# A change to a kernel

A Trainium2 kernel in raw Bass. Each change is traced through the code before it is run; then its result is given, and at the end why.

## The inputs

From the reference program:

~~~python
kernel_name = 'mk_macaron_d1_jaxref_r4_948a5a'
_drawn_inputs = setup_inputs
def setup_inputs(seed: int=0):
    np.random.seed(seed)
    _w = jnp.asarray
    def _L0_attn_setup():
        import jax, jax.numpy as jnp
        import numpy as np
        B, T, D, K = (4, 512, 512, 4)
        LN_EPS = 1e-05
        def _gated_scan(lam, z):
            b, t, d = z.shape
            k = lam.shape[0]
            a = jnp.broadcast_to(lam.astype(z.dtype), (b, t, d, k))
            zb = jnp.broadcast_to(z[..., None], (b, t, d, k))
            def combine(c1, c2):
                a1, b1 = c1
                a2, b2 = c2
                return (a1 * a2, b2 + a2 * b1)
            _, m = jax.lax.associative_scan(combine, (a, zb), axis=1)
            return m
        key = jax.random.key(seed)
        k_x, k_w = jax.random.split(key, 2)
        x = jax.random.normal(k_x, (B, T, D), dtype=jnp.float32)
        W = jax.random.normal(k_w, (D, D), dtype=jnp.float32) / np.sqrt(D)
        lam0 = jnp.asarray([0.999, 0.99, 0.9, 0.999], dtype=jnp.float32)
        lam_logit = jnp.log(lam0 / (1.0 - lam0))
        eta = jnp.asarray([1.0, 1.0, 1.0, 0.1], dtype=jnp.float32)
        gamma = jnp.ones((D,), dtype=jnp.float32)
        beta = jnp.zeros((D,), dtype=jnp.float32)
        return {'x': x, 'W': W, 'lam_logit': lam_logit, 'eta': eta, 'gamma': gamma, 'beta': beta}
    _L0_attn_in = _L0_attn_setup()
    def _L0_ffn_setup():
        import jax, jax.numpy as jnp
        import numpy as np
        DIM_IN = 512
        DIM_HIDDEN = 2048
        key = jax.random.key(seed)
        k_x, k_g, k_u, k_d = jax.random.split(key, 4)
        s_in = 1.0 / np.sqrt(DIM_IN)
        s_hid = 1.0 / np.sqrt(DIM_HIDDEN)
        x = jax.random.normal(k_x, (4, 512, DIM_IN), dtype=jnp.float32)
        w_gate = jax.random.uniform(k_g, (DIM_HIDDEN, DIM_IN), jnp.float32, -s_in, s_in)
        w_up = jax.random.uniform(k_u, (DIM_HIDDEN, DIM_IN), jnp.float32, -s_in, s_in)
        w_down = jax.random.uniform(k_d, (DIM_IN, DIM_HIDDEN), jnp.float32, -s_hid, s_hid)
        return {'x': x, 'w_gate': w_gate, 'w_up': w_up, 'w_down': w_down}
    _L0_ffn_in = _L0_ffn_setup()
    _d = {'L0_attn_x': _L0_attn_in['x'], 'L0_attn_W': _L0_attn_in['W'], 'L0_attn_lam_logit': _L0_attn_in['lam_logit'], 'L0_attn_eta': _L0_attn_in['eta'], 'L0_attn_gamma': _L0_attn_in['gamma'], 'L0_attn_beta': _L0_attn_in['beta'], 'L0_ffn_w_gate': _L0_ffn_in['w_gate'], 'L0_ffn_w_up': _L0_ffn_in['w_up'], 'L0_ffn_w_down': _L0_ffn_in['w_down']}
    _x0 = _d['L0_attn_x']
    _d['L0_attn_x'] = jax.random.normal(jax.random.fold_in(jax.random.key(seed), 1), (4, 512, 512), dtype=_x0.dtype)
    del _x0
    return _d
def setup_inputs(seed=0):
    import zlib
    import numpy as np
    out = dict(_drawn_inputs(seed))
    spreads = {'L0_attn_gamma': (1.0, 0.2), 'L0_attn_beta': (0.0, 0.1)}
    factors = {}
    for name, (base, spread) in spreads.items():
        noise = np.random.default_rng([zlib.crc32(name.encode()), seed]).standard_normal(out[name].shape)
        drawn = base * np.exp(spread * noise) if base else spread * noise
        out[name] = jnp.asarray(drawn.astype(out[name].dtype))
    for name, factor in factors.items():
        out[name] = (out[name] * factor).astype(out[name].dtype)
    return out
~~~

## The kernel

This version passes the check below. Parts that the changes do not touch are left out, as marked.

~~~python
from contextlib import ExitStack
import concourse.bass as bass
from concourse import mybir
F32 = mybir.dt.float32
F32R = mybir.dt.float32r
ALU = mybir.AluOpType
ACT = mybir.ActivationFunctionType
P = 128
EPS = 1e-5
S2, A11, S3, A12, S1, A22, S4 = range(7)
B11, B21, T2, T3, T1, T4, B22 = range(7)
def macaron_kernel(nc, x_in, w_ffn_in, w_scan_in, lam_logit_in, eta_in, gamma_in, beta_in, out):
    tiles, tokens, D = x_in.shape
    HT = w_ffn_in.shape[0]
    K = lam_logit_in.shape[0]
    DT = D // P
    ST = tokens // P
    W = DT * P
# ... lines 19 to 23 left out
    assert tokens == 512 and D == 512 and DT == ST == 4 and HT == 16 and tiles == 4 and K == 4
    with ExitStack() as ctx:
        def sb(name, shape, dt=F32):
            return ctx.enter_context(nc.sbuf_tensor(name, shape, dt))
        def sem(name):
            return ctx.enter_context(nc.semaphore(name))
        xt = sb("xt", [P, 7, 2, 2, tokens], F32R)
        zx = sb("zx", [P, 2, DT, tokens], F32R)
        hid1 = sb("hid1", [P, HT, tokens])
        hid0 = sb("hid0", [P, 2, 2, tokens], F32R)
# ... lines 34 to 39 stand in the diff
        gb = sb("gb", [P, 2, D])
        zw = sb("zw", [P, 2, W], F32R)
        ident = sb("ident", [P, P])
        lam = sb("lam", [P, K])
        lam_tmp = sb("lam_tmp", [P, 2, K])
        eta = sb("eta", [P, K])
# ... lines 46 to 55 left out
        post_mv = sb("post_mv", [P, 2, 2])
        post_ve = sb("post_ve", [P, 2])
        post_rstd = sb("post_rstd", [P, 2])
        gamma, beta = gb[:, 0, :], gb[:, 1, :]
        dn_raw = gb
        stage = [h_t[:, :, :].rearrange("p j (a n) -> p (j a) n", a=2),
                 x_tok[:, 12:16, :].rearrange("p j (a n) -> p (j a) n", a=2),
                 x_tok[:, 8:12, :].rearrange("p j (a n) -> p (j a) n", a=2)]
# ... lines 64 to 67 left out
        def made(k):
            return k - 1
        def upto(g):
            return g - 1
# ... lines 72 to 77 stand in the diff
        ps_d = [bank(f"ps_d{q}") for q in range(ST)]
        aux = bank("aux")
        d1_ps = [ps_a, ps_b, ps_c, aux]
        first_turn_ps = [ps_d[0], ps_d[1], ps_d[2], ps_d[3], ps_a, ps_b, ps_d[2], ps_d[3]]
        def by_tile(ps):
            return ps[:, :].rearrange("p (c n) -> p c n", c=DT)
# ... lines 84 to 90 left out
            return first_turn_ps[r] if k == 0 else ps_d[r % 4]
# ... lines 92 to 98 stand in the diff
            return hid1[:, 13 + si, :] if si < 2 else tmp[:, 4, :]
# ... lines 100 to 132 left out
        eta_arrived = sem("eta_arrived")
# ... lines 134 to 138 left out
        zw_stored = sem("zw_stored")
        items_stored = [sem(f"items_stored{u}") for u in range(2)]
        gua_loaded = [sem(f"gua_loaded{u}") for u in range(2)]
# ... lines 142 to 147 stand in the diff
        sums_ready = sem("sums_ready")
# ... lines 149 to 156 left out
        d_done = sem("d_done")
# ... lines 158 to 164 stand in the diff
        row_shifted = sem("row_shifted")
# ... lines 166 to 168 left out
        silu11, silu12, silu21, silu22 = sem("silu11"), sem("silu12"), sem("silu21"), sem("silu22")
# ... lines 170 to 175 stand in the diff
        dn_hi = sem("dn_hi")
# ... lines 177 to 182 left out
        zlo_ready = sem("zlo_ready")
        xlo_ready = sem("xlo_ready")
        gua_lo, gub_lo = sem("gua_lo"), sem("gub_lo")
# ... lines 186 to 191 left out
        row_x_ready = sem("row_x_ready")
        shift_ready = sem("shift_ready")
        raw_lo = sem("raw_lo")
        first_lo = sem("first_lo")
# ... lines 196 to 203 stand in the diff
            if n > 0:
                eng.wait_ge(semaphore, n)
# ... lines 206 to 209 left out
        def _(sp):
            x_v = x_in.rearrange("b (s p) d -> b p s d", p=P)
            out_v = out.rearrange("b (s p) d -> b p s d", p=P)
            def load_x_unit(r):
                sp.dma_start(x_tok[:, r, :], x_v[r // ST, :, r % ST, :]).then_inc(x_unit[r], 16)
            def load_stage(k):
# ... lines 216 to 222 left out
                elif k > 4:
                    last = 16 if k == 17 else k - 2
                    sp.wait_ge(gua_lo, made(last))
                    sp.wait_ge(gub_lo, made(last))
# ... lines 227 to 247 left out
            def keep_item(k, item):
                if item < 4:
                    sp.wait_ge(gua_lo, made(k))
                else:
                    sp.wait_ge(gub_lo, made(k))
# ... lines 253 to 257 left out
            def keep_zw(j):
                sp.wait_ge(zw_lo, j + 1)
                sp.dma_start(zw_kept[j], zw[:, :, :].bitcast(F32)).then_inc(zw_stored, 16)
# ... lines 261 to 268 left out
            def fetch_dn(n):
                if n >= 32 * PH:
# ... lines 271 to 281 stand in the diff
                sp.dma_start(out_v[b], x_tok[:, b * ST:(b + 1) * ST, :]).then_inc(out_stored, 16)
# ... lines 283 to 319 left out
            sp.dma_start(x_tok[:, 12:16, :], x_v[3]).then_inc(x_late[1], 16)
# ... lines 321 to 327 left out
            for n in range(18, 35):
# ... lines 329 to 333 left out
                if n == 29:
                    sp.dma_start(gamma, gamma_in.rearrange("(o d) -> o d", o=1).to_broadcast([P, D])
# ... lines 336 to 353 stand in the diff
                        for fetch in (fetch_a, fetch_b):
# ... lines 355 to 362 left out
                    if g + 2 < SETS * PH:
# ... lines 364 to 369 stand in the diff
                if p == 2:
                    sp.wait_ge(y1_added, 4 * p + 4)
                    store_tile(1)
            for q in range(ST):
                sp.wait_ge(y1_added, 4 * (PH - 1) + q + 1)
                sp.dma_start(out_v[3, :, q, :], x_tok[:, 3 * ST + q, :]).then_inc(out_stored, 16)
            sp.wait_ge(out_stored, 16 * 13)
        @block.scalar
        def _(act):
            def copy_p1(g):
# ... lines 380 to 389 left out
                act.copy(p1s(si), chain_bank(si)[:, :]).then_inc(p1_copied, 1)
# ... lines 391 to 455 left out
            def raw_hi_even(u):
                act.wait_ge(even_arrived[u], 16)
                act.copy(gu[:, u, A11:A12 + 1:2, 0, :], stage[u][:, 2:6:2, :]).then_inc(raw_hi, 1)
            def raw_hi_odd(u):
                act.wait_ge(odd_arrived[u], 16)
                act.copy(a21_part(u, 0), stage[u][:, 0, :]).then_inc(raw_hi, 1)
                act.copy(gu[:, u, A22, 0, :], stage[u][:, 6, :]).then_inc(raw_hi, 1)
# ... lines 463 to 466 left out
            def first_silu(name):
                act.wait_ge(plain_done, {"11": 1, "21": 2, "12": 5, "22": 6}[name])
                ps = {"11": ps_a, "21": ps_b, "12": ps_c, "22": aux}[name]
                done = {"11": silu11, "21": silu21, "12": silu12, "22": silu22}[name]
                act.activation(first_sg(name), ps[:, :], ACT.Silu).then_inc(done, 1)
            def dn_hi_of(h):
                act.wait_ge(dn_raw_arrived[h % 2], 16 * (h // 2 + 1))
                wait(act, d_done, h - 2)
                wait(act, dn_stored[h % 3], 16 * (h // 3))
                act.copy(dn[:, h % 3, 0, :], dn_raw[:, h % 2, :]).then_inc(dn_hi, 1)
            def zw_hi_of(j):
# ... lines 478 to 491 stand in the diff
                    act.wait_ge(first_lo, r + 1)
                l, s = r // 4, r % 4
                act.copy(tmp[:, 4 * l:4 * l + 4, s * P:(s + 1) * P], by_tile(turn_bank(k, r))
                         ).then_inc(placed_x, 1)
            def hi_first(r):
                act.wait_ge(turned_x, r + 1)
                act.copy(first_part(r, 0), turn_bank(0, r)[:, :].rearrange("p (o k n) -> p o k n", o=2, k=2)
                         ).then_inc(first_hi, 1)
            def hi_x(k, op):
# ... lines 501 to 508 left out
                act.copy(xt[:, op, 0, :, :], x_raw[op]).then_inc(xhi_ready, 1)
            def d1_hi(p, m):
                wait(act, d_done, 32 * p + 16 + m - 4 + 1 if m >= 4 else 32 * p)
# ... lines 512 to 517 left out
            x_v = x_in.rearrange("b (s p) d -> b p s d", p=P)
# ... lines 519 to 556 left out
            def first_quad(p):
                g, u = SETS * p, SETS * p + 1
                beside = p in (1, 2)
                copy_p1(g)
# ... lines 561 to 579 stand in the diff
            for p in range(PH):
                beside = p in (1, 2)
                if p > 0:
                    first_quad(p)
                for si in range(2, SETS):
# ... lines 585 to 589 left out
                    if up:
# ... lines 591 to 599 stand in the diff
                        silu_of(g, "11")
# ... lines 601 to 606 left out
                    if p == 0:
# ... lines 608 to 615 stand in the diff
                d1_hi(p, 1)
# ... lines 617 to 641 left out
        def _(pool):
# ... lines 643 to 660 left out
            def rstd_post(p, s):
                pool.wait_ge(post_ve_done, 8 * (p - 1) + s + 1)
                pool.tensor_tensor(post_rstd[:, s % 2:s % 2 + 1], post_ve[:, s % 2:s % 2 + 1],
                                   minus_half[:, 0:1], ALU.pow).then_inc(post_rstd_done, 1)
            def add_beta(p, v):
                pool.wait_ge(beta_arrived, 16)
                pool.wait_ge(row_z_ready, 8 * (p - 1) + v + 1)
                x = x_tok[:, 8 * ((p - 1) % 2) + v, :]
                pool.tensor_tensor(x, x, beta, ALU.add).then_inc(xb_done, 1)
            pool.memset(ident[:, :], 0.0).then_inc(const_set, 1)
# ... lines 671 to 685 left out
            sums(17)
# ... lines 687 to 703 stand in the diff
        @block.vector
        def _(dve):
            def c11(g):
# ... lines 707 to 710 left out
                dve.tensor_tensor(dst, p1s(si), p2_bank(si)[:, :], ALU.add).then_inc(c11_done, 1)
            def c22(g):
# ... lines 713 to 716 left out
                dve.tensor_tensor(dst, u3s(si), p5_bank(si)[:, :], ALU.add).then_inc(c22_done, 1)
            def c12(g):
# ... lines 719 to 722 left out
                dve.tensor_tensor(dst, u2s(si), p5_bank(si)[:, :], ALU.add).then_inc(c12_done, 1)
# ... lines 724 to 729 left out
            def gated22(g):
                p, q = g // SETS, g % SETS // 2
                dve.wait_ge(c22_done, upto(g))
                dve.wait_ge(silu22, 8 * p + q + 1)
                dve.tensor_tensor(hid1[:, 2 * q + 1, :], u3s(g % SETS), sg("22"), ALU.mult).then_inc(hid1_done, 1)
# ... lines 735 to 739 left out
            def gated21(g):
                p, q = g // SETS, g % SETS // 2
                dve.wait_ge(silu21, 8 * p + q + 1)
                dve.wait_ge(p4_done, upto(g))
                dve.tensor_tensor(sg("21"), sg("21"), chain_bank(g % SETS)[:, :], ALU.mult
                                  ).then_inc(hid21_done, 1)
# ... lines 746 to 784 left out
            def dn_lo_of(h):
                dve.wait_ge(dn_hi, h + 1)
                dve.tensor_tensor(dn[:, h % 3, 1, :], dn_raw[:, h % 2, :], dn[:, h % 3, 0, :].bitcast(F32),
                                  ALU.subtract).then_inc(dn_lo, 1)
# ... lines 789 to 792 left out
            def stats_x(k, c):
                t0 = 8 * (k % 2)
                for r in (2 * c, 2 * c + 1):
                    if k == 0:
                        dve.wait_ge(x_unit[r], 16)
                    if k == 1:
                        dve.wait_ge(x_late[r // 4], 16)
                    dve.bn_stats(lnx_st[:, r, :], x_tok[:, t0 + r, :])
                dve.drain()
                for r in (2 * c, 2 * c + 1):
                    dve.bn_aggr(lnx_mv[:, r, :], lnx_st[:, r, :]).then_inc(lnx_mv_done, 1)
                dve.wait_ge(lnx_mv_done, 8 * k + 2 * c + 2)
                dve.tensor_scalar(lnx_ve[:, 2 * c:2 * c + 2], lnx_mv[:, 2 * c:2 * c + 2, 1], EPS, None, ALU.add
                                  ).then_inc(lnx_ve_done, 1)
            def norm_x(k, r):
                dve.wait_ge(lnx_rstd_done, 4 * k + r // 2 + 1)
# ... lines 809 to 815 stand in the diff
                dve.wait_ge(first_hi, r + 1)
                dve.tensor_tensor(first_part(r, 1), turn_bank(0, r)[:, :].rearrange("p (o k n) -> p o k n", o=2, k=2),
                                  first_part(r, 0).bitcast(F32), ALU.subtract).then_inc(first_lo, 1)
            def lo_x(k, op):
                dve.wait_ge(xhi_ready, parts(k, op))
                dve.tensor_tensor(xt[:, op, 1, :, :], x_raw[op], xt[:, op, 0, :, :].bitcast(F32), ALU.subtract
                                  ).then_inc(xlo_ready, 1)
            def t_of(k, op):
                if op == T1:
                    dve.wait_ge(placed_x, 8 * k + 8)
                    dve.tensor_tensor(x_raw[T1], b12, x_raw[B11], ALU.subtract).then_inc(t_step, 1)
                if op == T2:
                    dve.wait_ge(t_step, 4 * k + 1)
                    dve.tensor_tensor(x_raw[T2], x_raw[B22], x_raw[T1], ALU.subtract).then_inc(t_step, 1)
                if op == T3:
                    dve.tensor_tensor(x_raw[T3], x_raw[B22], b12, ALU.subtract).then_inc(t_step, 1)
                if op == T4:
                    dve.wait_ge(t_step, 4 * k + 2)
                    dve.tensor_tensor(x_raw[T4], x_raw[B21], x_raw[T2], ALU.subtract).then_inc(t_step, 1)
            def stats_z(p, c):
                t0 = 8 * ((p - 1) % 2)
                for v in (2 * c, 2 * c + 1):
                    if v >= 4:
                        dve.wait_ge(y1_added, 4 * p)
                    else:
                        dve.wait_ge(y0_added, 4 * p)
                    dve.bn_stats(lnx_st[:, v, :], x_tok[:, t0 + v, :])
                dve.drain()
                for v in (2 * c, 2 * c + 1):
                    dve.bn_aggr(lnz_mv[:, v, :], lnx_st[:, v, :]).then_inc(lnz_mv_done, 1)
                dve.wait_ge(lnz_mv_done, 8 * (p - 1) + 2 * c + 2)
                dve.tensor_scalar(lnz_ve[:, 2 * c:2 * c + 2], lnz_mv[:, 2 * c:2 * c + 2, 1], EPS, None, ALU.add
# ... lines 848 to 900 stand in the diff
                dve.wait_ge(post_mv_done, n + 1)
                dve.tensor_scalar(post_ve[:, u:u + 1], post_mv[:, u, 1:2], EPS, None, ALU.add
# ... lines 903 to 910 stand in the diff
                u = s % 2
                x = x_tok[:, 8 * ((p - 1) % 2) + s, :]
# ... lines 913 to 919 stand in the diff
                dve.tensor_tensor(zx[:, 1, m % 4, :], hid1[:, m, :], zx[:, 0, m % 4, :].bitcast(F32),
# ... lines 921 to 926 stand in the diff
                if q < ST - 1:
# ... lines 928 to 964 stand in the diff
                    dn_lo_of(si)
# ... lines 966 to 981 stand in the diff
                c11(g)
                if beside:
                    norm_z(p, 0)
# ... lines 985 to 1005 stand in the diff
                gated12(u)
            def one_set(p, si):
# ... lines 1008 to 1015 left out
                if up:
                    lo0(g, 0)
                    gated22(g)
                    gated21(g)
# ... lines 1020 to 1024 left out
            def window(p):
                k = p + 1
# ... lines 1027 to 1033 stand in the diff
                    stats_x(k, 3)
                d1_lo(p, 2)
                for m in range(16):
                    if m == 0:
                        for q in range(ST):
# ... lines 1039 to 1117 left out
        def _(pe):
            def three(dst, a_hi, a_lo, b_hi, b_lo, start, stop, chained=False):
                pe.matmul(dst, a_hi, b_hi, start=start, stop=False, skip_group_check=chained)
                pe.matmul(dst, a_hi, b_lo, start=False, stop=False, skip_group_check=chained)
                return pe.matmul(dst, a_lo, b_hi, start=False, stop=stop, skip_group_check=chained)
            def six(dst, g, item, op, start):
                for k in range(2):
                    a = slice(k * P, (k + 1) * P)
                    last = three(dst[:, :], gu[:, g % 2, item, 0, a], gu[:, g % 2, item, 1, a],
# ... lines 1127 to 1220 left out
            def down0_end(p, h):
                if h == 0:
                    if p == 0:
                        pe.wait_ge(hid1_done, 2)
# ... lines 1225 to 1231 stand in the diff
                n = 32 * p + 16 + m
# ... lines 1233 to 1235 left out
                for q in range(ST):
                    if m == 0:
# ... lines 1238 to 1243 left out
                        if q == 3 and p in (1, 2):
                            pe.wait_ge(h_free, 8 * p)
                    a = slice(q * P, (q + 1) * P)
                    last = three(d1_ps[q][:, :], zx[:, 0, m % 4, a], zx[:, 1, m % 4, a], dn[:, s, 0, :],
                                 dn[:, s, 1, :], m == 0, m == HT - 1)
                    if m == HT - 1 and q < ST - 1:
                        last.then_inc(d1_last, 1)
                last.then_inc(d_done, 1)
# ... lines 1252 to 1254 left out
            def plain_part(dst, u, row, col, w_part, x_part, c=slice(0, tokens)):
                for j in range(2):
# ... lines 1257 to 1259 left out
                    for k in range(2):
                        last = pe.matmul(dst[:, c], w[:, k * P:(k + 1) * P], x[:, k, c],
# ... lines 1262 to 1264 left out
            def plain_first():
# ... lines 1266 to 1273 left out
                for h, c in enumerate(halves):
                    pe.wait_ge(first_lo, 2 * h + 2)
                    last = plain_part(ps_a, 0, 0, 0, 0, 1, c)
# ... lines 1277 to 1287 left out
            def turn_x(k, r):
                if k == 0 and r >= 4:
                    pe.wait_ge(row_shifted, r - 3)
                else:
                    pe.wait_ge(row_x_ready, 8 * k + r + 1 - (4 if k else 0))
# ... lines 1293 to 1303 left out
                for c in range(DT):
                    last = pe.transpose(ps[:, c * P:(c + 1) * P], row[:, c * P:(c + 1) * P], ident[:, :])
                last.then_inc(turned_x, 1)
            def turn_z(p, v):
                n = 8 * (p - 1)
                pe.wait_ge(row_z_ready, n + v + 1)
                if v == 0:
                    pe.wait_ge(y1_added, 4 * p)
# ... lines 1312 to 1376 stand in the diff
                turn_x(0, r)
# ... lines 1378 to 1402 left out
            def first_quad(p):
                g, u = SETS * p, SETS * p + 1
                beside = p in (1, 2)
# ... lines 1406 to 1421 left out
                if beside:
                    turn_z(p, 3)
# ... lines 1424 to 1427 left out
            for p in range(PH):
                if p > 0:
                    first_quad(p)
                for si in range(2, SETS):
# ... lines 1432 to 1444 stand in the diff
                    down0_begin(p, h)
# ... lines 1446 to 1480 left out
~~~

## The check

Each version is built for the chip and then run in the instruction-level simulator with its race detector on. The run must end, and the outputs must be finite and agree with the reference within bounds. A version can fail by a data race, a semaphore race, a deadlock, NaN or inf, wrong values, a read of memory that it has not written, or a refusal by the build. The simulator fills memory that was never written with NaN and refuses most reads of bytes that still belong to an earlier tile.

## Change 1, to the kernel above

~~~diff
--- before.py
+++ after.py
@@ -34,6 +34,8 @@
         tmp = sb("tmp", [P, 8, tokens])
         gu = sb("gu", [P, 2, 7, 2, HALF], F32R)
         dn = sb("dn", [P, 3, 2, D], F32R)
+        with nc.sbuf_tensor("zw_rows", [P, tiles * ST, D], F32R) as zw_rows:
+            pass
         x_tok = sb("x_tok", [P, tiles * ST, D])
         h_t = sb("h_t", [P, DT, tokens])
         rows = sb("rows", [P, 2, D])
@@ -72,6 +74,7 @@
         gu_kept = nc.dram_tensor("gu_kept", [SETS, P, 7, 2, HALF], F32).ap()
         dn_kept = nc.dram_tensor("dn_kept", [HT, P, 2, D], F32).ap()
         zw_kept = nc.dram_tensor("zw_kept", [DT, P, 2, W], F32).ap()
+        x_kept = nc.dram_tensor("x_kept", [2 * ST, P, D], F32).ap()
         def bank(name):
             return ctx.enter_context(nc.psum_tensor(name, [P, 512], F32))
         ps_a, ps_b, ps_c = bank("ps_a"), bank("ps_b"), bank("ps_c")
@@ -92,7 +95,14 @@
         def turn_z_bank(v):
             return ps_d[3] if v in (1, 3) else aux
         def row_z(v):
-            return rows[:, 1 if v in (1, 3, 5) else 0, :]
+            return zw[:, v % 2, :].bitcast(F32)
+        scan_sum = zw[:, 0, :].bitcast(F32)
+        post_row = zw[:, 1, :].bitcast(F32)
+        def group_rows(p):
+            return 8 * (p % 2)
+        def zw_chunk(p, k, part):
+            r = group_rows(p) + 4 * part
+            return zw_rows[:, r:r + 4, k * P:(k + 1) * P]
         def sg(name):
             return tmp[:, {"11": 0, "12": 1, "21": 2, "22": 3}[name], :]
         def p1s(si):
@@ -142,6 +152,8 @@
         gub_loaded = [sem(f"gub_loaded{u}") for u in range(2)]
         dn_loaded = [sem(f"dn_loaded{u}") for u in range(3)]
         zw_loaded = sem("zw_loaded")
+        x_stored = sem("x_stored")
+        x_back = [sem(f"x_back{b}") for b in range(2)]
         out_stored = sem("out_stored")
         const_set = sem("const_set")
         ident_ready = sem("ident_ready")
@@ -158,7 +170,6 @@
         d1_last = sem("d1_last")
         turned_x = sem("turned_x")
         turned_z = sem("turned_z")
-        turned_h = sem("turned_h")
         z_done = sem("z_done")
         exp_done = sem("exp_done")
         silu_loaded = sem("silu_loaded")
@@ -170,6 +181,7 @@
         hi0_ready = sem("hi0_ready")
         d1hi_ready = sem("d1hi_ready")
         zhi_ready = sem("zhi_ready")
+        placed_z = sem("placed_z")
         placed_x = sem("placed_x")
         xhi_ready = sem("xhi_ready")
         gua_hi, gub_hi = sem("gua_hi"), sem("gub_hi")
@@ -196,8 +208,7 @@
         row_z_ready = sem("row_z_ready")
         t_step = sem("t_step")
         scan_step = sem("scan_step")
-        z_free = sem("z_free")
-        sum_done = sem("sum_done")
+        total_done = sem("total_done")
         h_free = sem("h_free")
         post_done = sem("post_done")
         def wait(eng, semaphore, n):
@@ -271,11 +282,23 @@
                     return
                 sp.wait_ge(d_done, n - 2)
                 sp.dma_start(dn[:, n % 3, :, :].bitcast(F32), dn_kept[n % HT]).then_inc(dn_loaded[n % 3], 16)
-            def fetch_zw(i):
-                if i >= 16:
-                    return
-                wait(sp, z_done, i)
-                sp.dma_start(zw[:, :, :].bitcast(F32), zw_kept[i % DT]).then_inc(zw_loaded, 16)
+            def fetch_zw(p, j):
+                if j == 0 and p == 1:
+                    sp.wait_ge(zw_stored, 16 * DT)
+                if j == 0:
+                    sp.wait_ge(row_x_ready, 8 * p + 4)
+                    if p == 2:
+                        sp.wait_ge(x_stored, 16 * 8)
+                r = group_rows(p) + j
+                sp.dma_start(zw_rows[:, r:r + 5:4, :].bitcast(F32), zw_kept[j]).then_inc(zw_loaded, 16)
+            def keep_x(s):
+                sp.wait_ge(post_done, s + 1)
+                sp.dma_start(x_kept[s], x_tok[:, s, :]).then_inc(x_stored, 16)
+            def load_back(p, b):
+                sp.wait_ge(z_done, 8 * p)
+                r = group_rows(p) + 4 * b
+                rows_from = x_v[2 + b] if p == 1 else x_kept[4 * b:4 * b + 4].rearrange("s p d -> p s d")
+                sp.dma_start(x_tok[:, r:r + 4, :], rows_from).then_inc(x_back[b], 16)
             def store_unit(b, q):
                 sp.dma_start(out_v[b, :, q, :], x_tok[:, b * ST + q, :]).then_inc(out_stored, 16)
             def store_tile(b):
@@ -336,18 +359,18 @@
                                  ).then_inc(gamma_arrived, 16)
                     sp.dma_start(beta, beta_in.rearrange("(o d) -> o d", o=1).to_broadcast([P, D])
                                  ).then_inc(beta_arrived, 16)
-                if n == 31:
-                    sp.wait_ge(zw_stored, 16 * DT)
-                    fetch_zw(0)
             for item in range(7):
                 keep_item(17, item)
             for p in range(1, PH):
                 for si in range(SETS):
                     g = SETS * p + si
                     beside = p in (1, 2)
-                    z = si - 2 if 2 <= si < 6 else si - 6 if 10 <= si < 14 else None
-                    if beside and z is not None:
-                        fetch_zw(8 * (p - 1) + z + 1)
+                    if beside and 3 <= si < 7:
+                        fetch_zw(p, si - 3)
+                    if p == 1 and 10 <= si < 14:
+                        keep_x(si - 10)
+                    if beside and si == 15:
+                        load_back(p, 0)
                     if si == 0:
                         continue
                     if si == 1:
@@ -364,6 +387,10 @@
                         fetch_b(g + 2)
                 for n in range(32 * p + 14, 32 * p + 32):
                     fetch_dn(n + 3)
+                    if p == 1 and 14 <= n - 32 * p < 18:
+                        keep_x(n - 32 * p - 10)
+                    if p in (1, 2) and n == 32 * p + 19:
+                        load_back(p, 1)
                     if p >= 2 and n - 32 * p in (20, 22, 24, 26):
                         sp.wait_ge(y0_added, 4 * p + 4)
                         store_unit(2 * (p - 2), (n - 32 * p - 20) // 2)
@@ -478,14 +505,22 @@
                 act.wait_ge(zw_raw_arrived[j % 2], 16 * (j // 2 + 1))
                 wait(act, zw_stored, 16 * j)
                 act.copy(zw[:, 0, :], rows[:, j % 2, :]).then_inc(zw_hi, 1)
-            def hi_z(p, v):
-                if v == 0:
+            def place_z(p, v):
+                n = 8 * (p - 1)
+                if p == 1 and v == 0:
+                    act.wait_ge(gub_lo, made(17))
+                wait(act, zlo_ready, n if v < 4 else n + 4)
+                act.wait_ge(turned_z, n + v + 1)
+                s = v % 4
+                act.copy(h_t[:, :, s * P:(s + 1) * P], by_tile(turn_z_bank(v))).then_inc(placed_z, 1)
+            def hi_total(p, j):
+                n = 8 * (p - 1)
+                if j == 0:
                     act.wait_ge(d_done, 32 * p)
-                if v == 4:
-                    act.wait_ge(z_done, 8 * (p - 1) + 4)
-                act.wait_ge(turned_z, 8 * (p - 1) + v + 1)
-                s = v % 4
-                act.copy(zx[:, 0, :, s * P:(s + 1) * P], by_tile(turn_z_bank(v))).then_inc(zhi_ready, 1)
+                if j == 4:
+                    act.wait_ge(z_done, n + 4)
+                act.wait_ge(total_done, n + j + 1)
+                act.copy(zx[:, 0, j % 4, :], h_t[:, j % 4, :]).then_inc(zhi_ready, 1)
             def place_x(k, r):
                 act.wait_ge(turned_x, 8 * k + r + 1)
                 if k == 0:
@@ -561,19 +596,19 @@
                 silu_of(g, "11")
                 copy_p1(u)
                 if beside:
-                    hi_z(p, 0)
+                    place_z(p, 0)
                 copy_u2(g)
                 copy_u2(u)
                 if beside:
-                    hi_z(p, 1)
+                    place_z(p, 1)
                 copy_u3(g)
                 copy_u3(u)
                 hi0(u, 0)
                 if beside:
-                    hi_z(p, 2)
+                    place_z(p, 2)
                 silu_of(g, "22")
                 if beside:
-                    hi_z(p, 3)
+                    place_z(p, 3)
                 silu_of(g, "21")
                 hi0(u, 1)
                 silu_of(g, "12")
@@ -591,9 +626,11 @@
                         silu_of(g - 1, "12")
                     elif si > 2:
                         hi0(g - 1, 1)
+                    if beside and si == 7:
+                        place_z(p, 4)
                     copy_u2(g)
-                    if beside and si == 6:
-                        hi_z(p, 4)
+                    if beside and si == 7:
+                        place_z(p, 5)
                     if up:
                         hi0(g, 0)
                     else:
@@ -608,8 +645,16 @@
                         dn_hi_of(si)
                         if 5 <= si < 9:
                             zw_hi_of(si - 5)
-                    if beside and 6 <= si < 9:
-                        hi_z(p, si - 1)
+                    if beside and si == 7:
+                        place_z(p, 6)
+                        place_z(p, 7)
+                    if beside and si in (2, 4, 5, 6):
+                        hi_total(p, (2, 4, 5, 6).index(si))
+                    if beside and si == 11:
+                        for j in (4, 5, 6):
+                            hi_total(p, j)
+                    if beside and si == 12:
+                        hi_total(p, 7)
                 g = SETS * p + SETS - 1
                 d1_hi(p, 0)
                 hi0(g, 1)
@@ -687,17 +732,14 @@
             for p in (1, 2):
                 for c in range(4):
                     rstd_z(p, c)
-                for v in range(6):
+                for v in range(8):
                     add_beta(p, v)
-                rstd_post(p, 0)
-                add_beta(p, 6)
-                rstd_post(p, 1)
-                add_beta(p, 7)
-                rstd_post(p, 2)
-                rstd_post(p, 3)
+                for s in range(4):
+                    rstd_post(p, s)
                 rstd_x(p + 1, 0)
+                rstd_post(p, 4)
                 rstd_x(p + 1, 1)
-                for s in range(4, 8):
+                for s in range(5, 8):
                     rstd_post(p, s)
                 rstd_x(p + 1, 2)
                 rstd_x(p + 1, 3)
@@ -809,7 +851,7 @@
                 if k > 0:
                     dve.wait_ge(turned_x, 8 * k + r - 1)
                 if r < 2 and k in (2, 3):
-                    dve.wait_ge(turned_z, 8 * (k - 1))
+                    dve.wait_ge(total_done, 8 * (k - 1))
                 dve.tensor_scalar(row_x(k, r), x_tok[:, 8 * (k % 2) + r, :], lnx_mv[:, r, 0:1],
                                   lnx_rstd[:, r:r + 1], ALU.subtract, ALU.mult).then_inc(row_x_ready, 1)
             def lo_first(r):
@@ -848,53 +890,52 @@
                                   ).then_inc(lnz_ve_done, 1)
             def norm_z(p, v):
                 dve.wait_ge(lnz_rstd_done, 4 * (p - 1) + v // 2 + 1)
-                if v < 2:
-                    dve.wait_ge(turned_x, 8 * p + 8)
-                elif v < 4 or v == 6:
-                    dve.wait_ge(turned_z, 8 * (p - 1) + v - 1)
-                elif v == 7:
-                    dve.wait_ge(turned_z, 8 * (p - 1) + v)
+                n = 8 * (p - 1)
+                if v < 2 and p == 1:
+                    dve.wait_ge(zw_stored, 16 * DT)
+                elif v < 2:
+                    dve.wait_ge(post_done, n)
+                else:
+                    dve.wait_ge(turned_z, n + v - 1)
+                if v == 4:
+                    dve.wait_ge(total_done, n + 4)
                 dve.tensor_scalar(row_z(v), x_tok[:, 8 * ((p - 1) % 2) + v, :], lnz_mv[:, v, 0:1],
                                   lnz_rstd[:, v:v + 1], ALU.subtract, ALU.mult).then_inc(row_z_ready, 1)
-            def lo_z(p, v):
-                dve.wait_ge(zhi_ready, 8 * (p - 1) + v + 1)
-                s = slice(v % 4 * P, (v % 4 + 1) * P)
-                dve.tensor_tensor(zx[:, 1, :, s], by_tile(turn_z_bank(v)), zx[:, 0, :, s].bitcast(F32),
+            def lo_total(p, j):
+                dve.wait_ge(zhi_ready, 8 * (p - 1) + j + 1)
+                dve.tensor_tensor(zx[:, 1, j % 4, :], h_t[:, j % 4, :], zx[:, 0, j % 4, :].bitcast(F32),
                                   ALU.subtract).then_inc(zlo_ready, 1)
-            def scan_m(i, k):
+            def scan_m(j, k):
                 return dve.tensor_tensor_scan(rows[:, k % 2, :], lam[:, k:k + 1].to_broadcast([P, tokens]),
-                                              aux[:, :], 0.0, ALU.mult, ALU.add)
-            def scan_add(i, k, to):
-                return dve.scalar_tensor_tensor(h_t[:, i % 4, :], rows[:, k % 2, :], eta[:, k:k + 1], to,
-                                                ALU.mult, ALU.add)
+                                              h_t[:, j % 4, :], 0.0, ALU.mult, ALU.add)
+            def scan_add(k, to, total):
+                return dve.scalar_tensor_tensor(total, rows[:, k % 2, :], eta[:, k:k + 1], to, ALU.mult, ALU.add)
             def scan_begin(p, j):
-                i = 8 * (p - 1) + j
-                dve.wait_ge(eta_arrived, 16)
-                dve.wait_ge(turned_z, 8 * (p - 1) + (4 if j < 4 else 8))
-                dve.wait_ge(z_done, i + 1)
-                if j == 4:
-                    dve.wait_ge(post_done, 8 * (p - 1) + 4)
-                scan_m(i, 0).then_inc(scan_step, 1)
-                scan_m(i, 1).then_inc(scan_step, 1)
-                wait(dve, turned_h, 8 * (p - 1) if j < 4 else 8 * (p - 1) + 4)
-                dve.wait_ge(scan_step, 6 * i + 1)
-                scan_add(i, 0, aux[:, :]).then_inc(scan_step, 1)
-                dve.wait_ge(scan_step, 6 * i + 3)
-                scan_m(i, 2).then_inc(scan_step, 1)
+                n, i = 8 * (p - 1), 8 * (p - 1) + j
+                if j == 0:
+                    dve.wait_ge(eta_arrived, 16)
+                    dve.wait_ge(turned_x, 8 * p + 8)
+                dve.wait_ge(placed_z, n + (4 if j < 4 else 8))
+                dve.wait_ge(turned_z, n + (4 if j < 4 else 8))
+                wait(dve, total_done, i)
+                scan_m(j, 0).then_inc(scan_step, 1)
+                scan_m(j, 1).then_inc(scan_step, 1)
+                dve.wait_ge(scan_step, 7 * i + 1)
+                scan_add(0, h_t[:, j % 4, :], scan_sum).then_inc(scan_step, 1)
+                dve.wait_ge(scan_step, 7 * i + 3)
+                scan_m(j, 2).then_inc(scan_step, 1)
             def scan_end(p, j):
                 i = 8 * (p - 1) + j
-                total = h_t[:, i % 4, :]
-                scan_add(i, 1, total).then_inc(scan_step, 1)
-                dve.wait_ge(scan_step, 6 * i + 5)
-                scan_m(i, 3).then_inc(z_free, 1)
-                scan_add(i, 2, total).then_inc(scan_step, 1)
-                dve.wait_ge(z_free, i + 1)
-                dve.wait_ge(scan_step, 6 * i + 6)
-                scan_add(i, 3, total).then_inc(sum_done, 1)
+                scan_add(1, scan_sum, scan_sum).then_inc(scan_step, 1)
+                dve.wait_ge(scan_step, 7 * i + 5)
+                scan_m(j, 3).then_inc(scan_step, 1)
+                scan_add(2, scan_sum, scan_sum).then_inc(scan_step, 1)
+                dve.wait_ge(scan_step, 7 * i + 7)
+                scan_add(3, scan_sum, h_t[:, j % 4, :]).then_inc(total_done, 1)
             def post_begin(p, s):
                 n = 8 * (p - 1) + s
                 u = s % 2
-                dve.wait_ge(turned_h, n + 1)
+                dve.wait_ge(z_done, n + s + 1)
                 dve.bn_stats(post_st[:, :], aux[:, :])
                 dve.drain()
                 dve.bn_aggr(post_mv[:, u, :], post_st[:, :]).then_inc(post_mv_done, 1)
@@ -903,8 +944,10 @@
                                   ).then_inc(post_ve_done, 1)
                 dve.wait_ge(gamma_arrived, 16)
                 if s == 0:
-                    dve.wait_ge(turned_z, 8 * (p - 1) + 6)
-                dve.scalar_tensor_tensor(rows[:, 1, :], aux[:, :], post_mv[:, u, 0:1], gamma, ALU.subtract,
+                    dve.wait_ge(turned_z, n + 8)
+                else:
+                    dve.wait_ge(post_done, n + s)
+                dve.scalar_tensor_tensor(post_row, aux[:, :], post_mv[:, u, 0:1], gamma, ALU.subtract,
                                          ALU.mult).then_inc(h_free, 1)
             def post_end(p, s):
                 n = 8 * (p - 1) + s
@@ -913,7 +956,7 @@
                 dve.wait_ge(h_free, n + 1)
                 dve.wait_ge(xb_done, n + 1)
                 dve.wait_ge(post_rstd_done, n + 1)
-                dve.scalar_tensor_tensor(x, rows[:, 1, :], post_rstd[:, u:u + 1], x, ALU.mult, ALU.add
+                dve.scalar_tensor_tensor(x, post_row, post_rstd[:, u:u + 1], x, ALU.mult, ALU.add
                                          ).then_inc(post_done, 1)
             def d1_lo(p, m):
                 dve.wait_ge(d1hi_ready, 16 * p + m + 1)
@@ -921,6 +964,8 @@
                                   ALU.subtract).then_inc(d1lo_ready, 1)
             def add_y0(p, q):
                 dve.wait_ge(d_done, 32 * p + 16)
+                if p in (1, 2):
+                    dve.wait_ge(x_back[0], 16 * p)
                 x = x_tok[:, 8 * (p % 2) + q, :]
                 dve.scalar_tensor_tensor(x, ps_d[q][:, :], 0.5, x, ALU.mult, ALU.add).then_inc(y0_added, 1)
             def add_y1(p, q):
@@ -928,37 +973,47 @@
                     dve.wait_ge(d1_last, 3 * p + q + 1)
                 else:
                     dve.wait_ge(d_done, 32 * p + 32)
+                if p in (1, 2):
+                    dve.wait_ge(x_back[1], 16 * p)
                 x = x_tok[:, 8 * (p % 2) + 4 + q, :]
                 dve.scalar_tensor_tensor(x, d1_ps[q][:, :], 0.5, x, ALU.mult, ALU.add).then_inc(y1_added, 1)
             def before_c11(p, si):
                 if p in (1, 2):
-                    if si == 2:
-                        stats_z(p, 2)
-                        stats_z(p, 3)
-                    if si in (10, 15):
-                        post_end(p, 3 if si == 10 else 5)
-                    if si in (11, 12):
+                    if si in (5, 6, 7):
+                        lo_total(p, si - 4)
+                    if 9 <= si < 13:
+                        post_end(p, si - 9)
+                    if si == 12:
+                        lo_total(p, 4)
+                        lo_total(p, 5)
+                    if si == 13:
+                        lo_total(p, 7)
+                    if si in (13, 14):
                         dve.wait_ge(post_done, 8 * (p - 1) + 4)
-                        stats_x(p + 1, si - 11)
+                        stats_x(p + 1, si - 13)
+                    if si == 14:
+                        post_end(p, 4)
+                    if si == 15:
+                        post_end(p, 6)
                 if p == 0 and si in (9, 10):
                     stats_x(1, si - 9)
             def after_c11(p, si):
                 if p == 0:
                     gu_lo_a(si + 1)
                 if p in (1, 2):
-                    if 2 <= si < 6:
-                        scan_begin(p, si - 2)
-                    if 10 <= si < 14:
-                        scan_begin(p, si - 6)
-                    if si == 6:
-                        lo_z(p, 4)
-                        norm_z(p, 5)
-                    if 7 <= si < 10 or si >= 14:
-                        s = si - 7 if si < 10 else 2 * (si - 14) + 4
-                        post_begin(p, s)
-                        if si in (7, 8):
-                            norm_z(p, si - 1)
-                        post_end(p, s)
+                    if si in (2, 3, 6):
+                        scan_begin(p, {2: 0, 3: 1, 6: 3}[si])
+                    if si in (4, 5):
+                        scan_end(p, si - 3)
+                    if si == 7:
+                        norm_z(p, 6)
+                        norm_z(p, 7)
+                    if si in (8, 9, 12):
+                        scan_begin(p, {8: 4, 9: 5, 12: 7}[si])
+                    if si in (10, 11):
+                        scan_end(p, si - 5)
+                    if si in (14, 15):
+                        post_begin(p, {14: 5, 15: 7}[si])
             def before_c12(p, si):
                 if p == 0:
                     gu_lo_b(si + 1)
@@ -966,16 +1021,28 @@
                     if 5 <= si < 9:
                         zw_lo_of(si - 5)
                 if p in (1, 2):
-                    if 2 <= si < 6:
-                        scan_end(p, si - 2)
-                    if 10 <= si < 14:
-                        scan_end(p, si - 6)
-                    if si == 5:
+                    if si == 3:
+                        lo_total(p, 0)
+                    if si == 4:
+                        scan_begin(p, 2)
+                    if 8 <= si < 12:
+                        post_begin(p, si - 8)
+                    if si == 10:
+                        scan_begin(p, 6)
+                    if si in (2, 6, 8, 12):
+                        scan_end(p, {2: 0, 6: 3, 8: 4, 12: 7}[si])
+                    if si == 6:
                         norm_z(p, 4)
-                    if 6 <= si < 9:
-                        lo_z(p, si - 1)
-                    if si in (9, 14, 15):
-                        post_begin(p, {9: 3, 14: 5, 15: 7}[si])
+                        norm_z(p, 5)
+                    if si == 12:
+                        lo_total(p, 6)
+                    if si == 13:
+                        post_begin(p, 4)
+                    if si == 14:
+                        post_end(p, 5)
+                        post_begin(p, 6)
+                    if si == 15:
+                        post_end(p, 7)
             def first_quad(p):
                 beside = p in (1, 2)
                 g, u = SETS * p, SETS * p + 1
@@ -985,21 +1052,19 @@
                     norm_z(p, 1)
                 c11(u)
                 if beside:
-                    lo_z(p, 0)
                     norm_z(p, 2)
                 gated11(u)
                 if beside:
-                    lo_z(p, 1)
                     norm_z(p, 3)
                 c22(g)
                 c22(u)
+                if beside:
+                    stats_z(p, 2)
                 lo0(u, 0)
+                gated22(u)
+                gated21(u)
                 if beside:
-                    lo_z(p, 2)
-                gated22(u)
-                if beside:
-                    lo_z(p, 3)
-                gated21(u)
+                    stats_z(p, 3)
                 c12(g)
                 lo0(u, 1)
                 c12(u)
@@ -1027,7 +1092,6 @@
                 d1_lo(p, 0)
                 d1_lo(p, 1)
                 if p in (1, 2):
-                    post_end(p, 7)
                     dve.wait_ge(post_done, 8 * p)
                 if p < PH - 1:
                     stats_x(k, 2)
@@ -1225,7 +1289,7 @@
                     else:
                         pe.wait_ge(c12_done, upto(16 * p + 1))
                     if p in (1, 2):
-                        pe.wait_ge(zlo_ready, 8 * (p - 1) + 4)
+                        pe.wait_ge(placed_z, 8 * (p - 1) + 4)
                 down0(p, h, 2)
                 down0(p, h, 3).then_inc(d_done, 1)
             def down1(p, m):
@@ -1312,65 +1376,37 @@
                 if v == 1:
                     pe.wait_ge(placed_x, 8 * p + 8)
                 if v in (2, 3):
-                    pe.wait_ge(zlo_ready, n + v - 1)
-                if v == 4:
-                    pe.wait_ge(z_free, n + 4)
-                if v == 5:
-                    pe.wait_ge(zlo_ready, n + 5)
-                if v in (6, 7):
-                    pe.wait_ge(h_free, n + v - 5)
+                    pe.wait_ge(placed_z, n + v - 1)
+                if v >= 4:
+                    pe.wait_ge(placed_z, n + v)
                 ps, row = turn_z_bank(v), row_z(v)
                 for c in range(DT):
                     last = pe.transpose(ps[:, c * P:(c + 1) * P], row[:, c * P:(c + 1) * P], ident[:, :])
                 last.then_inc(turned_z, 1)
-            def turn_h(p, s):
+            def mix(p, s):
                 n = 8 * (p - 1)
-                pe.wait_ge(sum_done, n + (4 if s < 4 else 8))
-                if s in (0, 1, 2):
-                    pe.wait_ge(zlo_ready, n + 6 + s)
-                elif s == 4:
-                    pe.wait_ge(z_free, n + 8)
+                pe.wait_ge(zw_loaded, 64 * p)
+                pe.wait_ge(zlo_ready, n + (4 if s < 4 else 8))
+                if s == 0:
+                    pe.wait_ge(placed_z, n + 8)
                 else:
                     pe.wait_ge(h_free, n + s)
                 a = slice(s % 4 * P, (s % 4 + 1) * P)
-                for j in range(DT):
-                    last = pe.transpose(aux[:, j * P:(j + 1) * P], h_t[:, j, a], ident[:, :])
-                last.then_inc(turned_h, 1)
-            def mix(p, i):
-                n = 8 * (p - 1)
-                pe.wait_ge(zw_loaded, 16 * (n + i + 1))
-                if i == 0:
-                    pe.wait_ge(zlo_ready, n + 4)
-                elif i == 4:
-                    pe.wait_ge(zlo_ready, n + 8)
-                    pe.wait_ge(h_free, n + 4)
-                else:
-                    pe.wait_ge(z_free, n + i)
                 for k in range(DT):
-                    a = slice(k * P, (k + 1) * P)
-                    last = three(aux[:, :], zw[:, 0, a], zw[:, 1, a], zx[:, 0, k, :], zx[:, 1, k, :], k == 0,
-                                 k == DT - 1)
+                    last = three(by_tile(aux), zx[:, 0, k, a], zx[:, 1, k, a], zw_chunk(p, k, 0),
+                                 zw_chunk(p, k, 1), k == 0, k == DT - 1)
                 last.then_inc(z_done, 1)
-            def after_p2(p, si):
+            def beside_set(p, si, after):
                 if p not in (1, 2):
                     return
-                if 2 <= si < 6:
-                    mix(p, si - 2)
-                if si == 6:
-                    turn_z(p, 4)
-                if 7 <= si < 10:
-                    turn_h(p, si - 7)
-                if 10 <= si < 14:
-                    mix(p, si - 6)
-                if si >= 14:
-                    turn_h(p, 2 * (si - 14) + 4)
-            def after_p4(p, si):
-                if p not in (1, 2):
-                    return
-                if 6 <= si < 9:
-                    turn_z(p, si - 1)
-                if si in (9, 14, 15):
-                    turn_h(p, {9: 3, 14: 5, 15: 7}[si])
+                if si == 7:
+                    turn_z(p, {"p2": 4, "p6": 5, "p5": 6, "p4": 7}[after])
+                if after == "p2" and 8 <= si < 12:
+                    mix(p, si - 8)
+                if after == "p2" and si in (14, 15):
+                    mix(p, {14: 5, 15: 7}[si])
+                if after == "p4" and si in (13, 14):
+                    mix(p, {13: 4, 14: 6}[si])
             pe.wait_ge(ident_ready, 1)
             keep_warm(WARM)
             for r in range(4):
@@ -1432,13 +1468,15 @@
                     g = SETS * p + si
                     prod1(g)
                     prod2(g)
-                    after_p2(p, si)
+                    beside_set(p, si, "p2")
                     prod6(g)
                     down0_begin(p, si - 2)
+                    beside_set(p, si, "p6")
                     prod7(g)
                     prod5(g)
+                    beside_set(p, si, "p5")
                     prod4(g)
-                    after_p4(p, si)
+                    beside_set(p, si, "p4")
                     down0_end(p, si - 2)
                     prod3(g)
                 for h in (14, 15):
~~~

### Trace

1. The hunks in order.
- `zw_rows` [P,16,512] F32R is opened and closed just before `x_tok`, the same size in F32.
- DRAM `x_kept` is new.
- `row_z`, `scan_sum` and `post_row` move into `zw`; `group_rows` and `zw_chunk` are new.
- Semaphores: `x_stored`, `x_back[2]`, `placed_z`, `total_done` come; `turned_h`, `z_free`, `sum_done` go.
- SP: `fetch_zw(p, j)`, `keep_x` and `load_back` are new or changed, with new call places.
- ACT: `place_z` (PSUM to `h_t`) and `hi_total` (`h_t` to `zx`) replace `hi_z`.
- Pool: the order of `add_beta`, `rstd_post` and `rstd_x` changes.
- DVE: the scan now reads `h_t`, before the mixing; the post step reads `aux` after `mix`; hooks move.
- PE: `turn_h` goes, `mix` yields token rows, and the hooks become `beside_set`.

2. Is the algebra the same? The old mix took W chunks as stationary, then scanned along tokens. The new one scans z per channel, then mixes channels. The scan uses the same `lam[:, k]` and `eta[:, k]` for every channel, so the two linear maps commute. In `mix`, lhsT is `zx[:, 0, k, a]` (contraction by 128 tokens) and rhs is `zw_rows[:, r:r+4, k*P:(k+1)*P]`, [P,4,128]. Row r+j is `zw_kept[j]`, whose columns k*P.. held contraction block k for output block j. The output `by_tile(aux)` is [P,4,128]: 512 fp32, one bank, token rows, as the post step wants. Values hold.

3. The DMA shape: `zw_rows[:, r:r+5:4, :]` picks rows r and r+4, so [P,2,512] against `zw_kept[j]` [P,2,W=512]. For j=0..3 the hi parts fill r..r+3 and the lo parts r+4..r+7. `zw_chunk` reads part 1 at r+4. They match.

4. Does the alias destroy live x? For p=1, r=8: rows 8..15 hold x of tiles 2 and 3, which `norm_x(1, ..)` reads first. `row_x_ready` reaches 8k+r+1-4 = 12 after k=1, r=7, and the fetch waits 8p+4 = 12. For p=2, rows 0..7 hold the post results; the fetch waits 20 and `x_stored` 128, all eight `keep_x`. Each `keep_x(s)` waits `post_done` s+1. Partial counts of DMAs sharing a semaphore mislead, as the Trainium skill's DMA page says, but only the totals 128 and 64p are waited on here.

5. Is x back before the residual add? `load_back` waits `z_done` 8p, so every reader of `zw_rows` has ended. For p=1 it reloads `x_v[2]` and `x_v[3]`, still unmodified at that time; for p=2 `x_kept`. `add_y0` waits `x_back[0]` 16p and `add_y1` `x_back[1]` 16p: 16, then 32, one DMA per phase each. Closed.

6. The alias relies on the allocator giving `x_tok` the bytes just released. The sizes are equal and nothing is allocated between them. The allocator is not printed. Were the addresses different, the tensor would overlap something else, but an equal request straight after a release is the natural reuse.

7. `h_t` first writer: `place_z(1, 0)` waits `gub_lo` 16, the last staged set; stage 0 shares `h_t`. Later, v<4 waits `zlo_ready` n and v>=4 waits n+4, so all four `lo_total` reads precede the overwrite. At si=7 `lo_total(p, 3)` runs before c11, and `place_z(p, 4)` follows it. Ordered.

8. Scan counts. For i: m0 1, m1 2, add0 3, m2 4, add1 5, m3 6, add2 7, then `total_done`. m2 overwrites rows 0 after 7i+3 (add0 done). m3 overwrites rows 1 after 7i+5 (add1 done). add3 waits 7i+7 and writes `h_t` after m3 has read it. The next scan waits `total_done` i. The VectorE page warns that queue order alone does not make a read-after-write safe; each dependent read here has a wait. i=0, 3 and 15 give first steps 1, 22 and 106, consistent.

9. `zw` as rows. `norm_z(p, 4)` overwrites `scan_sum` in row 0 after `total_done` n+4; scan 4 rewrites it after `turned_z` n+8. `post_row` (row 1) waits `turned_z` n+8, then `post_done` n+s. p=1 waits `zw_stored` 64 first. `rows` is free for the scan at `turned_x` 8p+8, and `norm_x` waits `total_done` 8(k-1) before reuse. No overlap found.

10. Could set si=7 deadlock? PE: prod2, turn 4, prod6, turn 5, prod7, prod5, turn 6, prod4, turn 7. ACT: place 4, copy_u2, place 5, ..., place 6, place 7. DVE: lo_total 3, c11, norm 6 (turned n+5), norm 7 (turned n+6). Turn 5 needs place 4, which needs only turn 4 and lo_total 3. Turn 6 needs place 5 and norm 6. Turn 7 needs place 6, which needs turn 6. Rows 4 and 5 were normalised at si=6. ACT lines between place 5 and place 6 are partly left out; what shows there (`hi0(g, 0)`) needs DVE work before norm 6, which needs no place 6. No cycle in what is printed.

11. Mix and post. mix 0..3 sit at si 8..11; post_begin 0..3 before c12 of the same sets; post_end 0..3 at si 9..12. mix s waits `h_free` n+s, so `aux` is emptied first. hi_total 4 at si=11 waits `z_done` n+4, given by mix 3 at si=11. lo_total 7 is before c11 of si=13, and mix 4 is after prod4 of si=13. Then post_begin 4 at si=13, mix 5 at si=14 p2, begin 5, mix 6 at p4, begin 6, mix 7 at si=15 p2, begin 7, end 7. Each waits on something earlier.

12. Pool order: `rstd_x(p+1, 0)` needs stats at si=13, before post_begin 4; `rstd_post` 4 follows; `rstd_x` 1 needs stats at si=14, which precede post_end 4. `add_beta` 7 needs norm 7 at si=7. Consistent.

13. SP blocking: at si=15 it waits `z_done` 8p, mix 7 of the same set. That needs gate data fetched at si=13. Which `dn` row each iteration fetches is left out; the window's `fetch_dn(n + 3)` starts at row 17, so row 13 is fetched earlier. `load_back(p, 1)` follows `d_done` 32p+20, which does not need add_y1.

14. `zx` reuse by `d1_hi(p, 0)`: its waits at lines 512 to 517 are left out. Still, mix 7 precedes prod6 of set 15 on PE, whose matmuls complete in order by the TensorE page, and ACT's copy_u2 of that set needs prod6's result. Ordered anyway.

15. PSUM: turns 4..7 into `aux` wait `placed_z` n+v; turns 2 and 3 wait n+v-1, freeing `aux` and `ps_d[3]`. `down0_end` waits `placed_z` n+4 before `ps_d[3]`. No collision seen.

16. Weighing: no fault was met. The riskiest new access is PE's read of `zw_rows` over `x_tok`, closed by `pe.wait_ge(zw_loaded, 64 * p)` and, for the bytes it displaced, `row_x_ready` 8p+4 and `x_back`. Residual risk lies in the allocator's reuse and the left-out ACT lines. The forecast is a pass.

Verdict before the run: it passes the check (chance of passing: 72 in 100).

### Result

The version deadlocked.

~~~text
DeadlockException: Deadlock detected!
simulate(): machine quiescent with 55 timeline(s) still parked — deadlock:
  core 0 I-1540: parked on SemWait { wait: SyncWait { sync_type: semaphore, id: 159, ant_name: Some("p6_done"), wait_mode: sem_ge_imm, wait_value: Some(25), wait_reg: None }, receive_overhead_ns: 8 }
  core 0 I-2617: parked on SemWait { wait: SyncWait { sync_type: semaphore, id: 211, ant_name: Some("post_ve_done"), wait_mode: sem_ge_imm, wait_value: Some(2), wait_reg: None }, receive_overhead_ns: 35 }
[cut]
~~~

## Trying a fix

Two waits are printed: `post_ve_done` 2 and `p6_done` 25; the rest is cut. The first is Pool's `rstd_post(1, 1)`, which needs DVE's `post_begin(1, 1)`. There `n = 8 * (p - 1) + s` already holds s, yet change 1 wrote `dve.wait_ge(z_done, n + s + 1)`: 3 instead of 2. Only `mix(1, 2)` gives the third count, and it waits `h_free` 2, which comes later in that same `post_begin`. PE stops there, before prod6 of set 26, so the 25 is likely ACT's `copy_u2(26)`. The same slip stands in `dve.wait_ge(post_done, n + s)`: at s = 1 it asks 2, while only `post_end(1, 0)` has run. A repair must count s once in both; `mix` and `norm_z` define n without s and are right.

~~~diff
--- before.py
+++ after.py
@@ -936,5 +936,5 @@
                 n = 8 * (p - 1) + s
                 u = s % 2
-                dve.wait_ge(z_done, n + s + 1)
+                dve.wait_ge(z_done, n + 1)
                 dve.bn_stats(post_st[:, :], aux[:, :])
                 dve.drain()
@@ -947,5 +947,5 @@
                     dve.wait_ge(turned_z, n + 8)
                 else:
-                    dve.wait_ge(post_done, n + s)
+                    dve.wait_ge(post_done, n)
                 dve.scalar_tensor_tensor(post_row, aux[:, :], post_mv[:, u, 0:1], gamma, ALU.subtract,
                                          ALU.mult).then_inc(h_free, 1)
~~~

`post_begin(p, s)` now waits for exactly s + 1 mixes of its phase and s finished posts, all issued earlier, and `mix(p, s + 1)` then gets its `h_free`. `aux` stays protected, because no later mix can start before that count. The run stopped at set 26, so everything later is untested: `keep_x` after its first call, `load_back`, the second use of `zw_rows` and the allocator's alias. The printed counts there agree; a hidden race remains the main risk. Chance of passing: 77 in 100.

The patched version passed the check.

The run confirms that the two corrected counts end the deadlock, and that the later parts the forecast called untested pass the check too; the patched version was not run on a chip. The patch cures the fault and gives up nothing of the change. The try was wrong to call the allocator's alias untested: Pool was parked on `post_ve_done` 2, past `rstd_post(1, 0)`, so `post_begin(1, 0)` and with it `mix(1, 0)`, which reads `zw_rows`, had already run. The two hunks ran together, so the run proves neither alone. Tying `p6_done` 25 to `copy_u2(26)` was a guess at left-out lines. No other printed place needs mending.

## Why change 1 failed

The rule comes from the code's semaphore arithmetic: a wait may ask only for increments that can arrive without the waiting engine's own later ones. Before the change, `post_begin` waited `turned_h` at `n + 1`, with `s` counted once, and had no wait on `post_done`. The Trainium skill's page on debugging hangs names unsatisfiable semaphore waits as a cause, so a chip would hang as well (not run).

The trace in hindsight. Step 11 went wrong. Its "mix s waits `h_free` n+s, so `aux` is emptied first" is true of `mix`, but "Each waits on something earlier" is false: the step never put a number into the `z_done` wait of `post_begin`. It apparently took `n` to mean `8 * (p - 1)`, as it does in `mix`, although the line that adds `s` is printed in `post_begin` itself.

Step 9 made the same slip with "then `post_done` n+s": in that function the sum is `8 * (p - 1) + 2s`.

Step 12's Pool order is itself consistent, and the patched version keeps it. Step 13 reads SP's wait rightly too; in the failing run `mix` 7 was simply never reached. Step 16 looked for the residual risk in the allocator and the left-out ACT lines, but the fault stood in printed lines, and its forecast of a pass was wrong. The scan counts of step 8 recount correctly.

To carry over. When a change moves work between helpers that each define their own `n`, expand every wait target from that helper's definition for the first two trips, and set it against the increments that can arrive without the waiting engine's own later instructions.
